# A change to a kernel

A Trainium2 kernel in raw Bass. Each change is traced through the code before it is run; then its result is given, and at the end why.

## The inputs

The reference program's inputs, by name, type and shape:

~~~text
x: float32 [32, 64, 128]
ctx_1024: float32 [32, 64, 128]
fside_BxSx3_0: float32 [32, 64, 3]
L0_attn_gain: float32 []
L0_attn_w_q: float32 [128, 128]
L0_attn_w_k: float32 [128, 128]
L0_attn_w_v: float32 [128, 128]
L0_attn_w_o: float32 [128, 128]
L0_xattn_Wq: float32 [128, 128]
L0_xattn_bq: float32 [128]
L0_xattn_Wk: float32 [128, 128]
L0_xattn_bk: float32 [128]
L0_xattn_Wv: float32 [128, 128]
L0_xattn_bv: float32 [128]
L0_xattn_Wo: float32 [128, 128]
L0_xattn_bo: float32 [128]
L0_ffn_w_gate: int32 [384, 128]
L0_ffn_w_up: int32 [384, 128]
L0_ffn_w_down: int32 [128, 384]
L1_attn_w_q: float32 [128, 128]
L1_attn_s_q: float32 []
L1_attn_b_q: float32 [128]
L1_attn_w_k: float32 [128, 128]
L1_attn_s_k: float32 []
L1_attn_b_k: float32 [128]
L1_attn_w_v: float32 [128, 128]
L1_attn_s_v: float32 []
L1_attn_b_v: float32 [128]
L1_attn_w_o: float32 [128, 128]
L1_attn_s_o: float32 []
L1_attn_b_o: float32 [128]
L1_xattn_Wq: float32 [128, 128]
L1_xattn_bq: float32 [128]
L1_xattn_Wk: float32 [128, 128]
L1_xattn_bk: float32 [128]
L1_xattn_Wv: float32 [128, 128]
L1_xattn_bv: float32 [128]
L1_xattn_Wo: float32 [128, 128]
L1_xattn_bo: float32 [128]
L1_xattn_P: float32 [16, 16]
L1_ffn_w_gate: float32 [384, 128]
L1_ffn_w_up: float32 [384, 128]
L1_ffn_w_down: float32 [128, 384]
L2_attn_w_attn: float32 [128, 384]
L2_attn_w_proj: float32 [128, 128]
L2_xattn_ln_m_g: float32 [128]
L2_xattn_ln_m_b: float32 [128]
L2_xattn_ln_l_g: float32 [128]
L2_xattn_ln_l_b: float32 [128]
L2_xattn_Wq: float32 [128, 1024]
L2_xattn_Wkv: float32 [128, 2048]
L2_xattn_Wout: float32 [1024, 128]
L2_ffn_base_w: float32 [128, 128]
L2_ffn_base_b: float32 [128]
L2_ffn_lora_A: float32 [8, 128, 16]
L2_ffn_lora_B: float32 [8, 16, 128]
L2_ffn_router_w: float32 [8, 128]
L2_ffn_router_b: float32 [8]
L3_attn_Wq: float32 [128, 128]
L3_attn_Wk: float32 [128, 128]
L3_attn_Wv: float32 [128, 128]
L3_attn_conv_q: float32 [128, 4]
L3_attn_conv_k: float32 [128, 4]
L3_attn_conv_v: float32 [128, 4]
L3_attn_Wb: float32 [128, 4]
L3_attn_fir_s: float32 [128, 3]
L3_attn_fir_m: float32 [128, 15]
L3_attn_fir_l: float32 [128, 64]
L3_attn_gW1: float32 [2688, 256]
L3_attn_gb1: float32 [256]
L3_attn_gW2: float32 [256, 20]
L3_attn_gb2: float32 [20]
L3_attn_log_tau: float32 [4]
L3_attn_eps_logit: float32 [4, 5]
L3_attn_norm_w: float32 [32]
L3_attn_Wo: float32 [128, 128]
L3_xattn_Wq: float32 [128, 128]
L3_xattn_bq: float32 [128]
L3_xattn_Wk: float32 [128, 128]
L3_xattn_bk: float32 [128]
L3_xattn_Wv: float32 [128, 128]
L3_xattn_bv: float32 [128]
L3_xattn_Wo: float32 [128, 128]
L3_xattn_bo: float32 [128]
L3_ffn_router_w: float32 [128, 8]
L3_ffn_w1: float32 [8, 128, 128]
L3_ffn_w2: float32 [8, 128, 128]
L3_ffn_shared_gate_up: float32 [128, 256]
L3_ffn_shared_down: float32 [128, 128]
L3_ffn_shared_gate_w: float32 [128, 1]
~~~

## The kernel

This version passes the check below. Parts that the changes do not touch are left out, as marked.

~~~python
from contextlib import ExitStack
import numpy as np
import concourse.bass as bass
from concourse import mybir
ALU = mybir.AluOpType
ACT = mybir.ActivationFunctionType
AX = mybir.AxisListType.X
F32 = mybir.dt.float32
I32 = mybir.dt.int32
P = 128
SEQ = 64
B = 32
NTOK = B * SEQ
NT = NTOK // P
NS = 2
TS = 2
ST = TS * P
SQ = ST // SEQ
NITER = NT // (NS * TS)
H, HD = 16, 8
GR = 4
H2, D2 = 16, 64
KV2 = 2 * SEQ
HID = 384
NE = 8
RND = 1.5 * 2.0 ** 23
ARENA = 8704
PERIODS = np.geomspace(0.01, 1.0, 4).astype(np.float32)
INV_FREQ = (2.0 * np.pi / PERIODS).astype(np.float32)
PI_A, PI_B = 6.28125, 0.0019340515136718750
PI_C = float(2 * np.pi - PI_A - PI_B)
# ... lines 32 to 51 left out
    rows = np.arange(8)[:, None]
# ... lines 53 to 64 left out
def offsets(widths):
    at, n = {}, 0
    for name, w in widths:
        at[name] = (n, w)
        n += w
    return at, n
CONST_W = [(n, a.shape[1]) for n, a in constants().items()]
A_W = [("L0a_gain", 1)] + [(f"L0x_{n}", w) for n, w in (("Wq", P), ("Wk", P), ("Wv", P), ("Wo", P), ("bq", 1),
# ... lines 73 to 77 left out
RAW_W = [("L0a_w", 4 * P), ("L1f_w", 9 * P)]
C_W = [("L2a_w", 3 * P), ("L2a_Wo", P), ("L2x_mg", 1), ("L2x_mb", 1), ("L2x_lg", 1), ("L2x_lb", 1),
# ... lines 80 to 86 left out
NSTAT = 20 * 256
CONST, NCONST = offsets(CONST_W)
AW, NAW = offsets(A_W)
RAW, NRAW = offsets(RAW_W)
CW, NCW = offsets(C_W)
class Line:
    def __init__(self, sem, label, known):
        self.sem, self.label, self.known, self.made, self.n = sem, label, known, {}, 0
    def up(self, name=None):
        self.n += 1
        if name:
            assert name not in self.made, name
            self.made[name] = self.n
        return self.sem, 1
    def at(self, name):
        return self.sem, self.known.get((self.label, name), 1)
    def now(self):
        return self.sem, self.n
class Stream:
    def __init__(self, sems, label, known):
        self.pe, self.act, self.dve, self.pool = (Line(s, (label, n), known) for n, s in enumerate(sems))
        self.lines = (self.pe, self.act, self.dve, self.pool)
    def made(self):
        return {(line.label, name): n for line in self.lines for name, n in line.made.items()}
def bc(ap, axis, n):
    u = ap.unsqueeze(axis)
    shape = list(u.shape)
    shape[axis] = n
    return u.to_broadcast(shape)
def take_turns(programs):
    left = list(programs)
    steps = 0
    while left:
        for p in list(left):
            if next(p, "end") == "end":
                left.remove(p)
        steps += 1
    return steps
def decoder(nc, x, ctx_in, coords, const_d, aw_d, raw_d, intw_d, cw_d, stat_d, out, known):
    es = ExitStack()
    with es:
        def sb(name, shape, dt=F32):
            return es.enter_context(nc.sbuf_tensor(name, shape, dt))
        def sem(name):
            return es.enter_context(nc.semaphore(name))
        X = sb("X", [P, NT, P])
        CT = sb("CT", [P, NTOK])
        CN = sb("CN", [P, NTOK])
        ROT = sb("ROT", [P, 2, NTOK])
        XT = ROT[:, 0, :]
        CC = sb("CC", [P, NCONST])
        WA = sb("WA", [P, NAW])
        WC = sb("WC", [P, NCW])
# ... lines 140 to 143 left out
        AR = sb("AR", [P, NS, ARENA])
        MASKS = sb("MASKS", [P, 24])
        SM = sb("SM", [P, 64])
        PR5 = sb("PR5", [P, 44])
        PS = [es.enter_context(nc.psum_tensor(f"PS{s}", [P, 4, 512], F32)) for s in range(NS)]
        T, A, V, G, S = nc.tensor, nc.scalar, nc.vector, nc.gpsimd, nc.sync
        engine_names = ("pe", "act", "dve", "pool")
        main = Stream([sem(f"{e}_main") for e in engine_names], "main", known)
        streams = [Stream([sem(f"{e}_stream{s}") for e in engine_names], s, known)
                   for s in range(NS)]
        for s, st in enumerate(streams):
            st.s, st.ps, st.ar = s, PS[s], AR[:, s, :]
            st.x = sb(f"x{s}", [P, TS, P])
# ... lines 157 to 161 left out
            st.ot = sb(f"ot{s}", [P, ST])
            st.v2 = sb(f"v2{s}", [P, SQ * GR, 2, 32])
            st.bn = sb(f"bn{s}", [P, TS, 6])
            st.mv = sb(f"mv{s}", [P, TS, 2])
# ... lines 166 to 174 left out
        AM = sb("AM", [P, 16])
        SCB = sb("SCB", [P, 16])
        top = sb("top", [1, 1])
        def cc(name):
            o, w = CONST[name]
            return CC[:, o:o + w]
        def wa(name):
            o, w = AW[name]
            return WA[:, o:o + w]
        def wc(name):
            o, w = CW[name]
            return WC[:, o:o + w]
# ... lines 187 to 213 left out
        def all_done():
            lines = [line for st in every for line in st.lines if line.n]
            for eng in (T, A, V, G, S):
                for line in lines:
                    eng.wait_ge(line.sem, line.n)
            sems = [line.sem.num for st in every for line in st.lines]
            assert sems == list(range(sems[0], sems[-1] + 1))
            nc.all_engine_barrier(sems_to_clear=range(sems[0], sems[-1] + 1))
            for st in every:
                names.update(st.made())
                for line in st.lines:
                    line.n = 0
# ... lines 226 to 284 left out
        def vector_masks(o, w, name, scaled):
            v = main.dve
            for k, (bias, scale, mask) in enumerate((("bq", "sq", "parity"), ("bk", "sk", "pair"))):
                for h in range(2):
                    c, mk = o + 4 * k + 2 * h, cc(mask)[:, h:h + 1]
                    if scaled:
                        V.tensor_tensor(MASKS[:, c:c + 1], mk, w(f"{name}_{scale}"), ALU.mult).then_inc(*v.up())
                    else:
                        V.tensor_copy(MASKS[:, c:c + 1], mk).then_inc(*v.up())
                    V.tensor_tensor(MASKS[:, c + 1:c + 2], mk, w(f"{name}_{bias}"), ALU.mult).then_inc(*v.up())
# ... lines 295 to 381 left out
        def pool_norm(st, k):
            g = st.pool
            G.wait_ge(*st.dve.at(f"{k}.var1"))
            G.tensor_scalar(st.sc[:, 0:TS], st.mv[:, :, 1], 1e-5, None, ALU.add).then_inc(*g.up())
            G.wait_ge(*g.now())
            G.tensor_tensor(st.sc[:, 2:2 + TS], st.sc[:, 0:TS], cc("half_neg")[:, 0:TS], ALU.pow).then_inc(
                *g.up(f"{k}.rstd"))
            yield
            yield
        def tensor_norm(st, k):
            yield
            T.wait_ge(*st.dve.at(f"{k}.xn1"))
            for j in range(TS):
                m = T.transpose(st.ps[:, 0, j * P:(j + 1) * P], st.xn[:, j, :], ident)
            m.then_inc(*st.pe.up(f"{k}.xt"))
            yield
        def scalar_norm(st, k):
            yield
            A.wait_ge(*st.pe.at(f"{k}.xt"))
            A.copy(st.xt[:, :], st.ps[:, 0, 0:ST]).then_inc(*st.act.up(f"{k}.xt"))
            yield
        def tensor_values(st, k, src, weight, bank):
            w4_ = weight.rearrange("p (r g n) -> p r g n", r=GR, g=2)
            for q in range(SQ):
                for g in range(2):
                    m = T.matmul(st.ps[64 * g:64 * g + 64, bank, q * SEQ:(q + 1) * SEQ],
                                 lhsT=src[:, q * SEQ:(q + 1) * SEQ], rhs=w4_[:, :, g, :], start=True, stop=True)
            m.then_inc(*st.pe.up(f"{k}.values"))
        def scalar_values(st, k, bank):
            A.wait_ge(*st.pe.at(f"{k}.values"))
            for g in range(2):
                rows = slice(64 * g, 64 * g + 64)
                src_v = st.ps[rows, bank, 0:SQ * SEQ].rearrange("p (n h d) -> p n h d", h=2, d=HD)
                for h in range(2):
                    c = 16 * g + HD * h
                    A.copy(st.v2[rows, :, h, c:c + HD], src_v[:, :, h, :]).then_inc(*st.act.up(f"{k}.values{g}{h}"))
        def vector_softmax(st, k, width, E):
            v = st.dve
            for r in range(GR):
                n = 512 // width
                sc3 = st.ps[:, r, :].rearrange("p (a k) -> p a k", k=width)
                er = E[:, 512 * r:512 * r + 512]
                mx = st.sc[:, 64 + 8 * r:64 + 8 * r + n]
                V.wait_ge(*st.pe.at(f"{k}.scores{r}"))
                V.tensor_reduce(mx, sc3, AX, ALU.max).then_inc(*v.up())
                V.wait_ge(*v.now())
                V.tensor_tensor(er.rearrange("p (a k) -> p a k", k=width), sc3, bc(mx, 2, width),
                                ALU.subtract).then_inc(*v.up(f"{k}.below{r}"))
        def scalar_exps(st, k, E, scale):
            for r in range(GR):
                er = E[:, 512 * r:512 * r + 512]
                A.wait_ge(*st.dve.at(f"{k}.below{r}"))
                A.activation(er, er, ACT.Exp, scale=scale).then_inc(*st.act.up(f"{k}.exps{r}"))
        def tensor_turn(st, k, E):
            for r in range(GR):
                T.wait_ge(*st.act.at(f"{k}.exps{r}"))
                for n in range(4):
                    m = T.transpose(st.ps[:, r, n * P:(n + 1) * P], E[:, (4 * r + n) * P:(4 * r + n + 1) * P], ident)
                m.then_inc(*st.pe.up(f"{k}.turned{r}"))
        def scalar_turn(st, k, AT):
            for r in range(GR):
                A.wait_ge(*st.pe.at(f"{k}.turned{r}"))
                A.copy(AT[:, 512 * r:512 * r + 512], st.ps[:, r, :]).then_inc(*st.act.up(f"{k}.turned{r}"))
        def tensor_weigh(st, k, AT, line, ready):
            out_, sums = st.ps[:, 0, 0:ST], st.ps[:, 0, ST:2 * ST]
            T.wait_ge(*st.act.at(f"{k}.values11"))
            T.wait_ge(*line.at(f"{ready}0"))
            for r in range(GR):
                T.wait_ge(*line.at(f"{ready}{r}"))
                rows = slice(32 * r, 32 * r + 32)
                for q in range(SQ):
                    for h in range(2):
                        o = (r * SQ + q) * P + SEQ * h
                        T.matmul(out_[rows, q * SEQ:(q + 1) * SEQ], lhsT=st.v2[:, q * GR + r, h, :],
                                 rhs=AT[:, o:o + SEQ], start=(h == 0), stop=(h == 1))
                for h in range(2):
                    at_h = AT[:, 512 * r:512 * r + 512].rearrange("p (q h t) -> p q h t", q=SQ, h=2)[:, :, h, :]
                    m = T.matmul(sums[rows, :], lhsT=cc("key_sums")[:, 32 * h:32 * h + 32], rhs=at_h,
                                 start=(h == 0), stop=(h == 1))
            m.then_inc(*st.pe.up(f"{k}.weighed"))
        def vector_weigh(st, k, eps):
            v, rec = st.dve, st.ar[:, 4096:4096 + ST]
            out_, sums = st.ps[:, 0, 0:ST], st.ps[:, 0, ST:2 * ST]
            V.wait_ge(*st.pe.at(f"{k}.weighed"))
            if eps:
                V.tensor_scalar(rec, sums, eps, None, ALU.add).then_inc(*v.up())
                V.wait_ge(*v.now())
                V.reciprocal(rec, rec).then_inc(*v.up())
            else:
                V.reciprocal(rec, sums).then_inc(*v.up())
            V.wait_ge(*v.now())
            V.tensor_tensor(st.ot[:, :], out_, rec, ALU.mult).then_inc(*v.up(f"{k}.weighed"))
        def tensor_project(st, k, weight):
            for j in range(TS):
                m = T.matmul(st.ps[:, 3, j * P:(j + 1) * P], lhsT=st.ot[:, j * P:(j + 1) * P], rhs=weight,
                             start=True, stop=True)
            m.then_inc(*st.pe.up(f"{k}.out"))
        def vector_project(st, k, scale_o, res):
            V.wait_ge(*st.pe.at(f"{k}.out"))
            V.scalar_tensor_tensor(st.x[:, :, :], st.ps[:, 3, 0:ST].rearrange("p (j d) -> p j d", d=P), scale_o, res,
                                   ALU.mult, ALU.add).then_inc(*st.dve.up(f"{k}.x"))
        def tensor_attention(st, k, w, src, mix=False, rope=False):
            ps, ar = st.ps, st.ar
            E, AT = ar[:, 4096:6144], ar[:, 6144:8192]
            yield from tensor_norm(st, k)
            n = [("Wq", st.xt, 0, 0), ("Wk", src, 2, 0)]
            if rope:
                n += [("Wqp", st.xt, 0, ST), ("Wkp", src, 2, ST)]
            T.wait_ge(*st.act.at(f"{k}.xt"))
            for wn, s_, bank, o in n:
                m = T.matmul(ps[:, bank, o:o + ST], lhsT=w(f"{k}_{wn}"), rhs=s_[:, :], start=True, stop=True)
            m.then_inc(*st.pe.up(f"{k}.qk"))
            tensor_values(st, k, src, w(f"{k}_Wv"), 1)
            yield
            if mix:
                qp = ar[:, 0:16 * ST].rearrange("p (q g t) -> p q g t", q=SQ, g=H)
                kf = AT[:, ST:2 * ST]
                T.wait_ge(*st.act.at(f"{k}.values11"))
                for r in range(GR):
                    T.wait_ge(*st.dve.at(f"{k}.qp{(3, 4, 11, 12)[r]}"))
                    if r in (1, 3):
                        T.wait_ge(*st.act.at(f"{k}.qp{(0, 7, 0, 15)[r]}"))
                    for q in range(SQ):
                        for g in (2 * r, 2 * r + 1):
                            o = q * P + (g % 2) * SEQ
                            for h in range(2):
                                m = T.matmul(ps[64 * h:64 * h + 64, r, o:o + SEQ], lhsT=qp[:, q, 2 * g + h, :],
                                             rhs=kf[:, q * SEQ:(q + 1) * SEQ], start=True, stop=True)
                    m.then_inc(*st.pe.up(f"{k}.scores{r}"))
            else:
                qm = ar[:, 0:2 * ST].rearrange("p (q h t) -> p q h t", q=SQ, h=2)
                km = ar[:, 2 * ST:4 * ST].rearrange("p (q h t) -> p q h t", q=SQ, h=2)
                T.wait_ge(*st.act.at(f"{k}.operands" if rope else f"{k}.values11"))
                T.wait_ge(*st.dve.at(f"{k}.operands"))
                for r0 in (0, 2):
                    for q in range(SQ):
                        for r in (r0, r0 + 1):
                            rows = slice(32 * r, 32 * r + 32)
                            m = T.matmul(ps[:, r, q * P:(q + 1) * P], lhsT=qm[rows, q, :, :], rhs=km[rows, q, :, :],
                                         start=True, stop=True)
                            if q == SQ - 1:
                                m.then_inc(*st.pe.up(f"{k}.scores{r}"))
            yield
            tensor_turn(st, k, E)
            yield
            tensor_weigh(st, k, AT, st.act, f"{k}.turned")
            yield
            T.wait_ge(*st.act.at(f"{k}.biased"))
            tensor_project(st, k, w(f"{k}_Wo"))
            yield
        def scalar_attention(st, k, w, masks=None, mix=None, rope=False, scale_v=1.0):
            ps, ar, a = st.ps, st.ar, st.act
            E, AT = ar[:, 4096:6144], ar[:, 6144:8192]
            yield from scalar_norm(st, k)
            A.wait_ge(*st.pe.at(f"{k}.qk"))
            if mix is not None:
                qf, kf = AT[:, 0:ST], AT[:, ST:2 * ST]
                qp = ar[:, 0:16 * ST].rearrange("p (q g t) -> p q g t", q=SQ, g=H)
                A.activation(kf, ps[:, 2, 0:ST], ACT.Identity, bias=w(f"{k}_bk")).then_inc(*a.up())
                scalar_values(st, k, 1)
                A.wait_ge(*st.dve.at(f"{k}.qf"))
                for g in range(H):
                    if g % 8 >= 5:
                        A.activation(qp[:, :, g, :], qf.rearrange("p (q t) -> p q t", q=SQ), ACT.Copy,
                                     scale=mix[:, g:g + 1]).then_inc(*a.up(f"{k}.qp{g}"))
            else:
                km = ar[:, 2 * ST:4 * ST].rearrange("p (q h t) -> p q h t", q=SQ, h=2)
                if rope:
                    rq = ar[:, 4 * ST:8 * ST].rearrange("p (c n t) -> p c n t", c=2, n=2)
                    qm = ar[:, 0:2 * ST].rearrange("p (q h t) -> p q h t", q=SQ, h=2)
                    scalar_values(st, k, 1)
                    A.wait_ge(*st.dve.at(f"{k}.rotated"))
                    for n, (dst, mask) in enumerate(((qm, "parity"), (km, "pair"))):
                        A.activation(dst[:, :, 1, :], rq[:, 0, n, :].rearrange("p (q t) -> p q t", q=SQ), ACT.Copy,
                                     scale=cc(mask)[:, 1:2]).then_inc(*a.up(f"{k}.operands" if n else None))
                else:
                    for h in range(2):
                        o = masks + 4 + 2 * h
                        A.activation(km[:, :, h, :], ps[:, 2, 0:ST].rearrange("p (q t) -> p q t", q=SQ), ACT.Identity,
                                     scale=MASKS[:, o:o + 1], bias=MASKS[:, o + 1:o + 2]).then_inc(*a.up())
                    scalar_values(st, k, 1)
            yield
            scalar_exps(st, k, E, float(1 / np.sqrt(np.float32(HD))))
            yield
            scalar_turn(st, k, AT)
            yield
# ... lines 568 to 572 left out
        def vector_attention(st, k, w, masks=None, mix=None, rope=None, scale_o=1.0):
            ps, ar, v = st.ps, st.ar, st.dve
            E, AT = ar[:, 4096:6144], ar[:, 6144:8192]
# ... lines 576 to 586 left out
            else:
                qm = ar[:, 0:2 * ST].rearrange("p (q h t) -> p q h t", q=SQ, h=2)
                km = ar[:, 2 * ST:4 * ST].rearrange("p (q h t) -> p q h t", q=SQ, h=2)
                if rope is not None:
                    rq = ar[:, 4 * ST:8 * ST].rearrange("p (c n t) -> p c n t", c=2, n=2)
                    for c, biases in enumerate((("bq", "bk"), ("bqp", "bkp"))):
                        for n, bias in enumerate(biases):
                            V.scalar_tensor_tensor(rq[:, c, n, :], ps[:, 2 * n, c * ST:(c + 1) * ST], w(f"{k}_{bias}"),
                                                   rope[:, c, :], ALU.add, ALU.mult).then_inc(*v.up())
# ... lines 596 to 598 left out
                    V.wait_ge(*v.now())
                    for n, (dst, mask) in enumerate(((qm, "parity"), (km, "pair"))):
                        V.tensor_scalar(dst[:, :, 0, :], rq[:, 0, n, :].rearrange("p (q t) -> p q t", q=SQ),
                                        cc(mask)[:, 0:1], None, ALU.mult).then_inc(*v.up(f"{k}.operands" if n else None))
                else:
                    for h in range(2):
                        o = masks + 2 * h
                        V.tensor_scalar(qm[:, :, h, :], ps[:, 0, 0:ST].rearrange("p (q t) -> p q t", q=SQ),
                                        MASKS[:, o:o + 1], MASKS[:, o + 1:o + 2], ALU.mult, ALU.add).then_inc(
                            *v.up(f"{k}.operands" if h else None))
# ... lines 609 to 617 left out
        def pool_attention(st, k, w):
            yield from pool_norm(st, k)
            G.tensor_tensor(st.xb[:, :, :], st.x[:, :, :], bc(w(f"{k}_bo"), 1, TS), ALU.add).then_inc(
                *st.pool.up(f"{k}.xb"))
            for _ in range(5):
                yield
        def tensor_l0_attention(st):
# ... lines 625 to 638 left out
            for q in range(SQ):
                rows = slice(SEQ * (q % 2), SEQ * (q % 2) + SEQ)
                m = T.matmul(ps[:, q % 2, (q // 2) * P:(q // 2 + 1) * P], lhsT=qf[rows, q // 2, 0:P],
                             rhs=qf[rows, q // 2, P:2 * P], start=True, stop=True)
            m.then_inc(*st.pe.up(f"{k}.scores"))
            yield
            T.wait_ge(*st.dve.at(f"{k}.shares"))
# ... lines 646 to 651 left out
            for q in range(SQ):
                rows = slice(SEQ * (q % 2), SEQ * (q % 2) + SEQ)
                m = T.matmul(ps[rows, 2, (q // 2) * P:(q // 2 + 1) * P], lhsT=vt[:, q * SEQ:(q + 1) * SEQ],
                             rhs=mm[:, q * P:(q + 1) * P], start=True, stop=True)
# ... lines 656 to 688 left out
        def vector_l0_attention(st):
# ... lines 690 to 709 left out
            yield
            V.wait_ge(*st.pe.at(f"{k}.scores"))
            V.tensor_tensor(g4, ps[:, 0:2, 0:2 * P].rearrange("p a (b n) -> p a b n", b=2),
                            bc(bc(cc("head_bias"), 1, 2), 1, 2), ALU.add).then_inc(*v.up())
# ... lines 714 to 732 left out
        def pool_l0_attention(st):
            yield from pool_norm(st, "L0a")
            for _ in range(5):
                yield
# ... lines 737 to 753 left out
        def scalar_l0_ffn(st):
            k = "L0f"
            gate = st.ps[:, 0:2, :].rearrange("p b n -> p (b n)")[:, 0:3 * ST]
            yield from scalar_norm(st, k)
            A.wait_ge(*st.pe.at(f"{k}.hidden"))
            A.activation(st.ar[:, 0:3 * ST], gate, ACT.Tanh, scale=0.5).then_inc(*st.act.up(f"{k}.tanh"))
            yield
            yield
# ... lines 762 to 776 left out
        def pool_l0_ffn(st):
            yield from pool_norm(st, "L0f")
            yield
            yield
        def tensor_part_a(st, i):
            yield
            yield from tensor_l0_attention(st)
            yield from tensor_attention(st, "L0x", wa, st.ct)
            yield from tensor_l0_ffn(st)
            yield from tensor_attention(st, "L1a", wa, st.xt)
            yield from tensor_attention(st, "L1x", wa, st.ct, mix=True)
            yield from tensor_norm(st, "L1f")
            yield
# ... lines 790 to 820 left out
        def pool_part_a(st, i):
            yield
            yield from pool_l0_attention(st)
            yield from pool_attention(st, "L0x", wa)
            yield from pool_l0_ffn(st)
            yield from pool_attention(st, "L1a", wa)
            yield from pool_attention(st, "L1x", wa)
            yield from pool_norm(st, "L1f")
            yield
# ... lines 830 to 836 left out
        U = flat[:, 0:6144].rearrange("p (k n) -> p k n", k=3)
        Gt = flat[:, 6144:12288].rearrange("p (k n) -> p k n", k=3)
        XQ = [flat[:, 12288 + 512 * n:12800 + 512 * n] for n in range(2)]
        TH = [flat[:, 13312 + 1536 * n:14848 + 1536 * n].rearrange("p (k n) -> p k n", k=3) for n in range(2)]
        NC = 4
        CH = NTOK // NC
        XY = mybir.AxisListType.XY
        bank = [PS[n // 4][:, n % 4, :] for n in range(8)]
        def chunk(t, c):
            return t[:, :, c * CH:(c + 1) * CH]
        def tensor_scale(name, col, after=None):
            p, v = main.pe, main.dve
            if after:
                T.wait_ge(*v.at(f"{after}.scale"))
            T.wait_ge(*v.at(f"{name}.most"))
            T.transpose(bank[7][0:1, 0:P], col, ident).then_inc(*p.up(f"{name}.row"))
            T.wait_ge(*v.at(f"{name}.top"))
            T.matmul(bank[7][:, P:P + 1], lhsT=cc("one_row")[0:1, :], rhs=top[:, :], start=True, stop=True).then_inc(
                *p.up(f"{name}.top"))
        def vector_scale(name, dst, factor=None):
            p, v = main.pe, main.dve
            V.wait_ge(*p.at(f"{name}.row"))
            V.tensor_reduce(top[:, :], bank[7][0:1, 0:P], AX, ALU.max).then_inc(*v.up(f"{name}.top"))
            V.wait_ge(*p.at(f"{name}.top"))
            if factor is None:
                V.tensor_scalar(SCB[:, dst:dst + 1], bank[7][:, P:P + 1], float(1 / 32767.0), 1e-12, ALU.mult,
                                ALU.max).then_inc(*v.up())
            else:
                V.tensor_scalar(SCB[:, dst:dst + 1], bank[7][:, P:P + 1], factor, float(1 / 32767.0), ALU.mult,
                                ALU.mult).then_inc(*v.up())
                V.wait_ge(*v.now())
                V.tensor_scalar(SCB[:, dst:dst + 1], SCB[:, dst:dst + 1], 1e-12, None, ALU.max).then_inc(*v.up())
            V.wait_ge(*v.now())
            V.reciprocal(SCB[:, dst + 1:dst + 2], SCB[:, dst:dst + 1]).then_inc(*v.up(f"{name}.scale"))
        def tensor_l1_ffn():
            p, a, v = main.pe, main.act, main.dve
# ... lines 873 to 882 left out
            tensor_scale("up", AM[:, 9:10])
            tensor_scale("gate", AM[:, 10:11], after="up")
            for n in range(4):
# ... lines 886 to 891 left out
                T.wait_ge(*a.at(f"angles{n}"))
                for c, sel in enumerate(("cos_sel", "sin_sel")):
                    T.matmul(bank[2 + 2 * (n % 2) + c], lhsT=cc(sel)[0:8, :], rhs=rot8, start=True, stop=True).then_inc(
                        *p.up(f"rotation{n}{c}"))
# ... lines 896 to 906 left out
        def scalar_l1_ffn():
# ... lines 908 to 935 left out
            for c in range(NC):
                A.activation(chunk(Gt, c), chunk(Gt, c), ACT.Identity, scale=SCB[:, 10:11], bias=cc("round")).then_inc(
                    *a.up(f"product{c}"))
        def vector_most(dst, c):
            V.tensor_reduce(AM[:, dst:dst + 1], c, XY, ALU.max, apply_absolute_value=True).then_inc(*main.dve.up())
        def vector_l1_ffn():
            p, a, v = main.pe, main.act, main.dve
# ... lines 943 to 1003 left out
                xs = X[:, 4 * c:4 * c + 4, :]
                V.wait_ge(*p.at(f"out{c}"))
                V.scalar_tensor_tensor(xs, bank[c].rearrange("p (t d) -> p t d", d=P), SCB[:, 8:9], xs, ALU.mult,
                                       ALU.add).then_inc(*v.up())
        def scalar_prepare_c():
            a = main.act
            A.wait_ge(wc_there, 16)
            A.activation(PR5[:, 4:24], wc("L3a_eps"), ACT.Tanh, scale=0.5).then_inc(*a.up("paths.tanh"))
            A.activation(SM[:, 0:4], wc("L3a_tau"), ACT.Abs).then_inc(*a.up())
            A.wait_ge(*a.now())
            A.activation(SM[:, 0:4], SM[:, 0:4], ACT.Exp, scale=-1.0).then_inc(*a.up())
            A.wait_ge(*a.now())
            A.activation(SM[:, 0:4], SM[:, 0:4], ACT.Ln, bias=1.0).then_inc(*a.up("paths.log"))
        def vector_prepare_c():
            a, v, ta = main.act, main.dve, SM[:, 0:4]
            V.wait_ge(*a.at("paths.log"))
            V.scalar_tensor_tensor(ta, wc("L3a_tau"), 0.0, ta, ALU.max, ALU.add).then_inc(*v.up())
            V.tensor_scalar(PR5[:, 4:24], PR5[:, 4:24], 0.1, 0.1, ALU.mult, ALU.add).then_inc(*v.up())
            V.wait_ge(*v.now())
            V.tensor_scalar(ta, ta, 0.5, None, ALU.add).then_inc(*v.up())
            V.tensor_reduce(PR5[:, 28:32], PR5[:, 4:24].rearrange("p (h c) -> p h c", c=5), AX, ALU.add).then_inc(*v.up())
            V.wait_ge(*v.now())
            V.reciprocal(PR5[:, 0:4], ta).then_inc(*v.up())
            V.tensor_scalar(PR5[:, 24:28], PR5[:, 28:32], -1.0, 1.0, ALU.mult, ALU.add).then_inc(*v.up())
        tensor_l1_ffn()
        scalar_l1_ffn()
        scalar_prepare_c()
        vector_l1_ffn()
        vector_prepare_c()
        all_done()
        def tensor_l2_attention(st):
            k, ps, ar = "L2a", st.ps, st.ar
            w = wc("L2a_w")
            dst = ar[:, 1024:2048].rearrange("p (k q h t) -> p k q h t", k=2, q=SQ, h=2)
            yield from tensor_norm(st, k)
            T.wait_ge(*st.act.at(f"{k}.xt"))
            for n in range(2):
                m = T.matmul(ps[:, 0, n * ST:(n + 1) * ST], lhsT=w[:, n * P:(n + 1) * P], rhs=st.xt[:, :],
                             start=True, stop=True)
            m.then_inc(*st.pe.up(f"{k}.qk"))
            tensor_values(st, k, st.xt, w[:, 2 * P:3 * P], 1)
            yield
            T.wait_ge(*st.act.at(f"{k}.keys"))
            T.wait_ge(*st.dve.at(f"{k}.queries"))
            for r0 in (0, 2):
                for q in range(SQ):
                    for r in (r0, r0 + 1):
                        rows = slice(32 * r, 32 * r + 32)
                        m = T.matmul(ps[:, r, q * P:(q + 1) * P], lhsT=dst[rows, 1, q, :, :], rhs=dst[rows, 0, q, :, :],
                                     start=True, stop=True)
                        if q == SQ - 1:
                            m.then_inc(*st.pe.up(f"{k}.scores{r}"))
            yield
            tensor_weigh(st, k, ar[:, 6144:8192], st.dve, f"{k}.masked")
            yield
            T.wait_ge(*st.dve.at(f"{k}.weighed"))
            tensor_project(st, k, wc("L2a_Wo"))
            yield
        def scalar_l2_attention(st):
            k, ps, ar, a = "L2a", st.ps, st.ar, st.act
            lo, f = ar[:, 0:512], ar[:, 512:1024]
            dst = ar[:, 1024:2048].rearrange("p (k q h t) -> p k q h t", k=2, q=SQ, h=2)
            yield from scalar_norm(st, k)
            scalar_values(st, k, 1)
            A.wait_ge(*st.dve.at(f"{k}.low"))
            A.activation(lo, lo, ACT.Exp).then_inc(*a.up(f"{k}.exps"))
            A.wait_ge(*st.dve.at(f"{k}.features"))
            for h in range(2):
                A.activation(dst[:, 1, :, h, :], f[:, ST:2 * ST].rearrange("p (q t) -> p q t", q=SQ), ACT.Copy,
                             scale=cc("pair")[:, h:h + 1]).then_inc(*a.up(f"{k}.keys" if h else None))
            for _ in range(4):
                yield
        def vector_l2_attention(st):
            k, ps, ar, v = "L2a", st.ps, st.ar, st.dve
            lo, f = ar[:, 0:512], ar[:, 512:1024]
            dst = ar[:, 1024:2048].rearrange("p (k q h t) -> p k q h t", k=2, q=SQ, h=2)
            AT = ar[:, 6144:8192]
            yield from vector_norm(st, k)
            V.wait_ge(*st.pe.at(f"{k}.qk"))
            V.tensor_scalar(lo, ps[:, 0, :], 0.0, None, ALU.min).then_inc(*v.up(f"{k}.low"))
            V.wait_ge(*st.act.at(f"{k}.exps"))
            V.scalar_tensor_tensor(f, ps[:, 0, :], 0.0, lo, ALU.max, ALU.add).then_inc(*v.up(f"{k}.features"))
            V.wait_ge(*v.now())
            for h in range(2):
                V.tensor_scalar(dst[:, 0, :, h, :], f[:, 0:ST].rearrange("p (q t) -> p q t", q=SQ),
                                cc("parity")[:, h:h + 1], None, ALU.mult).then_inc(*v.up(f"{k}.queries" if h else None))
            yield
            for r in range(GR):
                V.wait_ge(*st.pe.at(f"{k}.scores{r | 1}"))
                V.tensor_tensor(AT[:, 512 * r:512 * r + 512].rearrange("p (n k) -> p n k", k=P),
                                ps[:, r, :].rearrange("p (q k) -> p q k", k=P), bc(cc("causal"), 1, SQ),
                                ALU.mult).then_inc(*v.up(f"{k}.masked{r}"))
            yield
            vector_weigh(st, k, 1e-6)
            yield
            vector_project(st, k, 1.0, st.x[:, :, :])
            yield
        def pool_l2_attention(st):
            yield from pool_norm(st, "L2a")
            for _ in range(4):
                yield
        def cross_parts(st):
            ar = st.ar
            qB = ar[:, 0:2048].rearrange("p (c q h t) -> p c q h t", c=8, q=2, h=2)
            kf = ar[:, 2048:4096]
            vB = ar[:, 4096:4096 + 2 * H2 * (D2 + 1)].rearrange("p (q n) -> p q n", q=2)
            return qB, kf, vB, ar[:, 6400:8448], ar[:, 2048:4096]
        def tensor_l2_cross(st):
            ps = st.ps
            qB, kf, vB, E, AT = cross_parts(st)
            kB = kf.rearrange("p (c n) -> p c n", c=8)
            O, OT = E[:, 0:1024], E[:, 1024:2048]
            yield from tensor_norm(st, "L2x")
            yield
            T.wait_ge(*st.dve.at("L2x.xn_second1"))
            for j in range(TS):
                m = T.transpose(ps[:, 0, j * P:(j + 1) * P], st.xn[:, j, :], ident)
            m.then_inc(*st.pe.up("L2x.latents"))
            yield
            for half in range(TS):
                k = f"L2x{half}"
                q0 = 2 * half
                kvt = st.kvt[:, q0:q0 + 2, :]
                T.wait_ge(*st.act.at("L2x.latents"))
                if half:
                    T.wait_ge(*st.dve.at("L2x0.x"))
                for c in range(8):
                    m = T.matmul(ps[:, c // 4, (c % 4) * P:(c % 4 + 1) * P], lhsT=wc("L2x_Wq")[:, c * P:(c + 1) * P],
                                 rhs=kvt[:, :, SEQ:KV2], start=True, stop=True)
                m.then_inc(*st.pe.up(f"{k}.queries"))
                for q in range(2):
                    b0 = 2 - 2 * q
                    if q:
# ... lines 1137 to 1142 left out
                yield
                for n, b0 in enumerate((2, 0)):
                    T.wait_ge(*st.act.at(f"{k}.values{n}"))
                    for c in range(4):
                        m = T.matmul(ps[:, b0 + c // 2, (c % 2) * 256:(c % 2) * 256 + 256],
                                     lhsT=wc("L2x_Wkv")[:, (4 * n + c) * P:(4 * n + c + 1) * P], rhs=kvt,
                                     start=True, stop=True)
                    m.then_inc(*st.pe.up(f"{k}.keys{n}"))
                yield
                T.wait_ge(*st.dve.at(f"{k}.keys0"))
                T.wait_ge(*st.act.at(f"{k}.keys1"))
                for q in range(2):
                    for c in range(8):
                        m = T.matmul(ps[:, 2 * q + c // 4, (c % 4) * P:(c % 4 + 1) * P], lhsT=qB[:, c, q, :, :],
                                     rhs=kB[:, c, q * KV2:(q + 1) * KV2], start=True, stop=True)
                        if c % 4 == 3:
                            m.then_inc(*st.pe.up(f"{k}.scores{2 * q + c // 4}"))
                yield
                tensor_turn(st, k, E)
# ... lines 1162 to 1284 left out
                V.tensor_tensor(ties, ties, bc(cc("before").rearrange("p (e j) -> p e j", e=NE), 1, TS),
                                ALU.mult).then_inc(*v.up())
# ... lines 1287 to 1314 left out
        def scalar_l2_ffn(st):
            k = "L2f"
            lg = st.sc[:, 8:24].rearrange("p (j e) -> p j e", j=TS)
            yield from scalar_norm(st, k)
            A.wait_ge(*st.dve.at(f"{k}.below"))
            A.activation(lg, lg, ACT.Exp).then_inc(*st.act.up(f"{k}.exps"))
            yield
            A.wait_ge(*st.pe.at(f"{k}.shares_t"))
            A.copy(st.ar[:, ST:2 * ST], st.ps[:, 0, 0:ST]).then_inc(*st.act.up(f"{k}.shares_t"))
            yield
            yield
# ... lines 1326 to 1364 left out
        def pool_l2_ffn(st):
            k = "L2f"
            yield from pool_norm(st, k)
            G.tensor_tensor(st.xb[:, :, :], st.x[:, :, :], bc(wc("L2f_bb"), 1, TS), ALU.add).then_inc(
                *st.pool.up(f"{k}.xb"))
            for _ in range(3):
                yield
        FILTERS = ((3, 0), (15, 3), (64, 18))
        TAPS = [(tap, n) for tap in range(64) for n in range(3) if tap < FILTERS[n][0]]
        class Delta:
            def __init__(self, st):
                ar, sc, ps, D0 = st.ar, st.sc, st.ps, 3072
                self.s3, self.fir = ar[:, 0:768], ar[:, 768:1536]
                self.q_t, self.k_t, self.v_t = (ar[:, k * ST:(k + 1) * ST] for k in range(3))
                self.paths = ar[:, 1536:2816].rearrange("p (j c n) -> p j c n", j=TS, c=5)
                self.bv = ar[:, 2816:3072].rearrange("p (j n) -> p j n", j=TS)
# ... lines 1381 to 1385 left out
                def blocks(k, base):
                    return ar[:, D0 + base + 256 * k:D0 + base + 256 * k + 256].rearrange("p (n k) -> p n k", k=32)
                self.gram, self.g32 = blocks(0, 1280), blocks(1, 1280)
                self.tc, self.ttc, self.pc, self.wv = (blocks(k, 4096) for k in range(4))
                self.yv, self.zv = self.pc, self.tc
                self.up = [blocks(k, 0) for k in range(5)]
                self.lt = ar[:, D0 + 2048:D0 + 2560].rearrange("p (n k) -> p n k", k=SEQ)
                self.bank = [ps[:, k, 0:256].rearrange("p (n k) -> p n k", k=32) for k in range(3)]
                self.pr, self.p4 = ar[:, D0:D0 + 1280], ar[:, 1536:2816].rearrange("p (n d) -> p n d", d=32)
                self.sT, self.hg = ar[0:80, D0 + 1280:D0 + 1280 + ST], ar[:, D0 + 1536:D0 + 2048]
                self.o, self.sq2 = ar[:, D0 + 2048:D0 + 2304], ar[:, D0 + 2304:D0 + 2560]
                self.quarters = [slice(32 * b, 32 * b + 32) for b in range(4)]
        def tensor_l3_attention(st):
            k, ps, sc, d = "L3a", st.ps, st.sc, Delta(st)
            p, a, v = st.pe, st.act, st.dve
            def products(name, bank, lhs, rhs, pair=0):
                for n in range(8):
                    for b, rows in enumerate(d.quarters):
                        src = d.quarters[b ^ pair]
                        m = T.matmul(ps[rows, bank, n * 32:(n + 1) * 32], lhsT=lhs[src, n, :], rhs=rhs(src, n),
                                     start=True, stop=True)
                m.then_inc(*p.up(name))
            yield from tensor_norm(st, k)
            T.wait_ge(*a.at(f"{k}.xt"))
            for n in range(3):
                T.matmul(ps[:, n // 2, (n % 2) * ST:(n % 2 + 1) * ST], lhsT=wc("L3a_w")[:, n * P:(n + 1) * P],
                         rhs=st.xt[:, :], start=True, stop=True)
            for j in range(TS):
                m = T.matmul(ps[:, 2, j * 4:j * 4 + 4], lhsT=st.xt[:, j * P:(j + 1) * P], rhs=wc("L3a_Wb"),
                             start=True, stop=True)
            m.then_inc(*p.up(f"{k}.qkv"))
            yield
            T.wait_ge(*a.at(f"{k}.squares"))
            for n in range(2):
                for j in range(TS):
                    m = T.matmul(ps[:, 2, 16 + (n * TS + j) * 4:16 + (n * TS + j) * 4 + 4],
                                 lhsT=d.acc[:, n * ST + j * P:n * ST + (j + 1) * P], rhs=cc("headsel"),
                                 start=True, stop=True)
            m.then_inc(*p.up(f"{k}.norms"))
            for j in range(TS):
                m = T.transpose(ps[:, 3, j * P:(j + 1) * P], d.v_t[:, j * P:(j + 1) * P], ident)
            m.then_inc(*p.up(f"{k}.v_tokens"))
            yield
            T.wait_ge(*a.at(f"{k}.path4"))
            T.wait_ge(*v.at(f"{k}.bv"))
            for j in range(TS):
                for h, feats in enumerate(d.quarters):
                    for b, rows in enumerate(d.quarters):
                        t0, t1 = j * P + 32 * b, j * P + 32 * (b ^ 1 if b % 2 == 0 else b)
                        for o, t in ((0, t0), (64, t1)):
                            m = T.matmul(ps[rows, h, o + j * 32:o + j * 32 + 32], lhsT=d.k_t[feats, t0:t0 + 32],
                                         rhs=d.k_t[feats, t:t + 32], start=True, stop=True)
                    for g in range(2):
                        t = j * P + 64 * g
                        m = T.matmul(ps[64 * g:64 * g + 64, h, 128 + j * SEQ:128 + (j + 1) * SEQ],
                                     lhsT=d.k_t[feats, t:t + SEQ], rhs=d.q_t[feats, t:t + SEQ], start=True, stop=True)
            m.then_inc(*p.up(f"{k}.grams"))
            yield
            T.wait_ge(*v.at(f"{k}.local"))
            T.wait_ge(*a.at(f"{k}.g32"))
            for n in range(1, 5):
                T.wait_ge(*st.pool.at(f"{k}.up{n}"))
                T.wait_ge(*v.at(f"{k}.inverse{n - 1}"))
                products(f"{k}.up{n}", 0, d.up[n], lambda src, n: d.tc[src, n, :])
                T.wait_ge(*v.at(f"{k}.scaled{n}"))
                if n < 4:
                    products(f"{k}.step{n}", 1, d.ttc, lambda src, n: d.pc[src, n, :])
                else:
                    products(f"{k}.step{n}", 2, d.pc, lambda src, n: d.ttc[src, n, :])
                yield
            T.wait_ge(*v.at(f"{k}.inverse4"))
            products(f"{k}.y", 0, d.ttc, lambda src, n: d.bv[src, n % TS, 32 * (n // TS):32 * (n // TS) + 32])
            yield
            T.wait_ge(*v.at(f"{k}.y"))
            products(f"{k}.z", 1, d.g32, lambda src, n: d.yv[src, n, :], pair=1)
            yield
            T.wait_ge(*v.at(f"{k}.z"))
            products(f"{k}.w", 2, d.ttc, lambda src, n: d.zv[src, n, :])
            yield
            T.wait_ge(*v.at(f"{k}.w"))
            for n in range(8):
                for b, rows in enumerate(d.quarters):
                    keys = slice(64 * (b // 2), 32 * b + 32)
                    m = T.matmul(ps[rows, 0, n * 32:(n + 1) * 32], lhsT=d.lt[keys, n, 32 * (b % 2):32 * (b % 2) + 32],
                                 rhs=d.wv[keys, n, :], start=True, stop=True)
            m.then_inc(*p.up(f"{k}.delta"))
            yield
            T.wait_ge(*v.at(f"{k}.path3"))
            for j in range(TS):
                for n in range(3):
                    m = T.transpose(ps[:, j, n * P:(n + 1) * P], d.fir[:, n * ST + j * P:n * ST + (j + 1) * P], ident)
            m.then_inc(*p.up(f"{k}.filtered"))
            yield
            T.wait_ge(*v.at(f"{k}.moments"))
            for j in range(TS):
                m = T.transpose(ps[0:80, 0, j * P:(j + 1) * P], sc[:, 320 + 80 * j:400 + 80 * j], ident)
            m.then_inc(*p.up(f"{k}.moments"))
            yield
            T.wait_ge(*a.at(f"{k}.moments"))
            for c in range(2):
                T.matmul(ps[:, 1, c * ST:(c + 1) * ST], lhsT=wc("L3a_gW1")[:, c * P:(c + 1) * P], rhs=st.xt[:, :],
                         start=True, stop=False)
                m = T.matmul(ps[:, 1, c * ST:(c + 1) * ST], lhsT=G1S[0:80, c * P:(c + 1) * P], rhs=d.sT,
                             start=False, stop=True)
            m.then_inc(*p.up(f"{k}.hidden"))
            yield
            T.wait_ge(*a.at(f"{k}.gelu"))
            for j in range(TS):
                for c in range(2):
                    m = T.matmul(ps[:, 2, j * 32:j * 32 + 20], lhsT=d.hg[:, c * ST + j * P:c * ST + (j + 1) * P],
                                 rhs=wc("L3a_gW2")[:, c * 20:(c + 1) * 20], start=(c == 0), stop=(c == 1))
            m.then_inc(*p.up(f"{k}.logits"))
            yield
            T.wait_ge(*v.at(f"{k}.mixture"))
            for j in range(TS):
                m = T.transpose(ps[:, 3, j * P:(j + 1) * P], d.o[:, j * P:(j + 1) * P], ident)
            m.then_inc(*p.up(f"{k}.mixture_t"))
            yield
            T.wait_ge(*a.at(f"{k}.mixture_t"))
            for j in range(TS):
                m = T.matmul(ps[:, 3, ST + j * P:ST + (j + 1) * P], lhsT=st.ot[:, j * P:(j + 1) * P], rhs=wc("L3a_Wo"),
                             start=True, stop=True)
            m.then_inc(*p.up(f"{k}.out"))
            yield
        def scalar_l3_attention(st):
            k, ps, sc, d = "L3a", st.ps, st.sc, Delta(st)
            p, a, v, g = st.pe, st.act, st.dve, st.pool
            yield from scalar_norm(st, k)
            A.wait_ge(*p.at(f"{k}.qkv"))
# ... lines 1515 to 1570 left out
        def vector_l3_attention(st):
# ... lines 1572 to 1619 left out
            V.wait_ge(*a.at(f"{k}.g32"))
            V.tensor_tensor(d.lt.rearrange("p (h j) k -> p h j k", h=4),
                            ps[:, :, 128:256].rearrange("p h (j k) -> p h j k", j=TS),
                            bc(bc(cc("within"), 1, TS), 1, 4), ALU.mult).then_inc(*v.up(f"{k}.local"))
# ... lines 1624 to 1655 left out
            V.wait_ge(*p.at(f"{k}.w"))
            V.tensor_tensor(d.wv, d.yv, d.bank[2], ALU.subtract).then_inc(*v.up(f"{k}.w"))
            yield
            taps(done + 26, len(TAPS))
# ... lines 1660 to 1851 left out
        def pool_l3_ffn(st):
            yield from pool_norm(st, "L3f")
            for _ in range(5):
                yield
        def tensor_part_c(st, i):
            yield
            yield from tensor_l2_attention(st)
            yield from tensor_l2_cross(st)
            yield from tensor_l2_ffn(st)
            yield from tensor_l3_attention(st)
            yield from tensor_attention(st, "L3x", wc, st.ct, rope=True)
            yield from tensor_l3_ffn(st)
        def scalar_part_c(st, i):
            cols = bass.ds(i * (NS * ST) + st.s * ST, ST)
            A.copy(st.ct[:, :], CT[:, cols]).then_inc(*st.act.up())
            A.copy(st.kvt[:, :, 0:SEQ], CN[:, cols].rearrange("p (q t) -> p q t", q=SQ)).then_inc(*st.act.up())
            yield
            yield from scalar_l2_attention(st)
            yield from scalar_l2_cross(st)
            yield from scalar_l2_ffn(st)
            yield from scalar_l3_attention(st)
            yield from scalar_attention(st, "L3x", wc, rope=True)
            yield from scalar_l3_ffn(st)
# ... lines 1875 to 1888 left out
        def pool_part_c(st, i):
            yield
            yield from pool_l2_attention(st)
            yield from pool_l2_cross(st)
            yield from pool_l2_ffn(st)
            yield from pool_l3_attention(st)
            yield from pool_attention(st, "L3x", wc)
            yield from pool_l3_ffn(st)
# ... lines 1897 to 1904 left out
def kernel(**inputs):
# ... lines 1906 to 1909 left out
    def rows(vec):
        return np.broadcast_to(np.reshape(vec, (1, -1)), (P, np.size(vec)))
    def col(vec):
        return np.reshape(vec, (P, 1))
    def chunks(a):
        return a.reshape(-1, P, a.shape[1]).transpose(1, 0, 2).reshape(P, -1)
    def pack(table, widths):
        parts = [table[n] for n, _ in widths]
        for p_, (n, w) in zip(parts, widths):
            assert p_.shape == (P, w), (n, p_.shape, w)
        return np.ascontiguousarray(np.concatenate(parts, axis=1))
# ... lines 1921 to 1968 left out
    for _ in range(2):
        nc = bacc.Bacc("TRN2", target_bir_lowering=False, num_devices=1)
        aps = [nc.dram_tensor(n, a.shape, mybir.dt.from_np(a.dtype), kind="ExternalInput").ap() for n, a in arrays.items()]
        out = nc.dram_tensor("out_0", (NTOK, P), F32, kind="ExternalOutput").ap()
# ... lines 1973 to 1976 left out
~~~

## The check

Each version is built for the chip and then run in the instruction-level simulator with its race detector on. The run must end, and the outputs must be finite and agree with the reference within bounds. A version can fail by a data race, a semaphore race, a deadlock, NaN or inf, wrong values, a read of memory that it has not written, or a refusal by the build. The simulator fills memory that was never written with NaN and refuses most reads of bytes that still belong to an earlier tile. The race detector takes semaphore waits and drains, with what follows from them, as order. Queue order serves between TensorE's matmuls and transposes, except in the row-tile case below; on another engine it does not order a compute instruction's write after an earlier compute instruction's read, whatever the distance. It also counts as data races, when nothing orders them, two engines on one PSUM bank and 32-partition quadrant, reads included; two matmuls from different row tiles of one tiling mode into one bank and quadrant; and two Pool instructions in which different Q7 cores both read or both write the same 16 partitions, the cores being counted from each operand's start partition. A wait on an engine's compute instruction covers its earlier compute instructions. Most reads of SBUF or PSUM bytes last written under another tensor's name are refused, padding included.

## Change 1, to the kernel above

~~~diff
--- before.py
+++ after.py
@@ -448,13 +448,16 @@
             T.wait_ge(*line.at(f"{ready}0"))
             for r in range(GR):
                 T.wait_ge(*line.at(f"{ready}{r}"))
-                rows = slice(32 * r, 32 * r + 32)
-                for q in range(SQ):
-                    for h in range(2):
+            for q in range(SQ):
+                for h in range(2):
+                    for r in range(GR):
+                        rows = slice(32 * r, 32 * r + 32)
                         o = (r * SQ + q) * P + SEQ * h
                         T.matmul(out_[rows, q * SEQ:(q + 1) * SEQ], lhsT=st.v2[:, q * GR + r, h, :],
                                  rhs=AT[:, o:o + SEQ], start=(h == 0), stop=(h == 1))
-                for h in range(2):
+            for h in range(2):
+                for r in range(GR):
+                    rows = slice(32 * r, 32 * r + 32)
                     at_h = AT[:, 512 * r:512 * r + 512].rearrange("p (q h t) -> p q h t", q=SQ, h=2)[:, :, h, :]
                     m = T.matmul(sums[rows, :], lhsT=cc("key_sums")[:, 32 * h:32 * h + 32], rhs=at_h,
                                  start=(h == 0), stop=(h == 1))
@@ -513,14 +516,13 @@
                 km = ar[:, 2 * ST:4 * ST].rearrange("p (q h t) -> p q h t", q=SQ, h=2)
                 T.wait_ge(*st.act.at(f"{k}.operands" if rope else f"{k}.values11"))
                 T.wait_ge(*st.dve.at(f"{k}.operands"))
-                for r0 in (0, 2):
-                    for q in range(SQ):
-                        for r in (r0, r0 + 1):
-                            rows = slice(32 * r, 32 * r + 32)
-                            m = T.matmul(ps[:, r, q * P:(q + 1) * P], lhsT=qm[rows, q, :, :], rhs=km[rows, q, :, :],
-                                         start=True, stop=True)
-                            if q == SQ - 1:
-                                m.then_inc(*st.pe.up(f"{k}.scores{r}"))
+                for q in range(SQ):
+                    for r in range(GR):
+                        rows = slice(32 * r, 32 * r + 32)
+                        m = T.matmul(ps[:, r, q * P:(q + 1) * P], lhsT=qm[rows, q, :, :], rhs=km[rows, q, :, :],
+                                     start=True, stop=True)
+                        if q == SQ - 1:
+                            m.then_inc(*st.pe.up(f"{k}.scores{r}"))
             yield
             tensor_turn(st, k, E)
             yield
@@ -1045,14 +1047,13 @@
             yield
             T.wait_ge(*st.act.at(f"{k}.keys"))
             T.wait_ge(*st.dve.at(f"{k}.queries"))
-            for r0 in (0, 2):
-                for q in range(SQ):
-                    for r in (r0, r0 + 1):
-                        rows = slice(32 * r, 32 * r + 32)
-                        m = T.matmul(ps[:, r, q * P:(q + 1) * P], lhsT=dst[rows, 1, q, :, :], rhs=dst[rows, 0, q, :, :],
-                                     start=True, stop=True)
-                        if q == SQ - 1:
-                            m.then_inc(*st.pe.up(f"{k}.scores{r}"))
+            for q in range(SQ):
+                for r in range(GR):
+                    rows = slice(32 * r, 32 * r + 32)
+                    m = T.matmul(ps[:, r, q * P:(q + 1) * P], lhsT=dst[rows, 1, q, :, :], rhs=dst[rows, 0, q, :, :],
+                                 start=True, stop=True)
+                    if q == SQ - 1:
+                        m.then_inc(*st.pe.up(f"{k}.scores{r}"))
             yield
             tensor_weigh(st, k, ar[:, 6144:8192], st.dve, f"{k}.masked")
             yield
@@ -1089,7 +1090,7 @@
                                 cc("parity")[:, h:h + 1], None, ALU.mult).then_inc(*v.up(f"{k}.queries" if h else None))
             yield
             for r in range(GR):
-                V.wait_ge(*st.pe.at(f"{k}.scores{r | 1}"))
+                V.wait_ge(*st.pe.at(f"{k}.scores{r}"))
                 V.tensor_tensor(AT[:, 512 * r:512 * r + 512].rearrange("p (n k) -> p n k", k=P),
                                 ps[:, r, :].rearrange("p (q k) -> p q k", k=P), bc(cc("causal"), 1, SQ),
                                 ALU.mult).then_inc(*v.up(f"{k}.masked{r}"))
@@ -1433,9 +1434,11 @@
                     for b, rows in enumerate(d.quarters):
                         t0, t1 = j * P + 32 * b, j * P + 32 * (b ^ 1 if b % 2 == 0 else b)
                         for o, t in ((0, t0), (64, t1)):
-                            m = T.matmul(ps[rows, h, o + j * 32:o + j * 32 + 32], lhsT=d.k_t[feats, t0:t0 + 32],
-                                         rhs=d.k_t[feats, t:t + 32], start=True, stop=True)
-                    for g in range(2):
+                            T.matmul(ps[rows, h, o + j * 32:o + j * 32 + 32], lhsT=d.k_t[feats, t0:t0 + 32],
+                                     rhs=d.k_t[feats, t:t + 32], start=True, stop=True)
+            for j in range(TS):
+                for g in range(2):
+                    for h, feats in enumerate(d.quarters):
                         t = j * P + 64 * g
                         m = T.matmul(ps[64 * g:64 * g + 64, h, 128 + j * SEQ:128 + (j + 1) * SEQ],
                                      lhsT=d.k_t[feats, t:t + SEQ], rhs=d.q_t[feats, t:t + SEQ], start=True, stop=True)
@@ -1464,10 +1467,10 @@
             yield
             T.wait_ge(*v.at(f"{k}.w"))
             for n in range(8):
-                for b, rows in enumerate(d.quarters):
-                    keys = slice(64 * (b // 2), 32 * b + 32)
-                    m = T.matmul(ps[rows, 0, n * 32:(n + 1) * 32], lhsT=d.lt[keys, n, 32 * (b % 2):32 * (b % 2) + 32],
-                                 rhs=d.wv[keys, n, :], start=True, stop=True)
+                for g in range(2):
+                    rows = slice(64 * g, 64 * g + 64)
+                    m = T.matmul(ps[rows, 0, n * 32:(n + 1) * 32], lhsT=d.lt[rows, n, :], rhs=d.wv[rows, n, :],
+                                 start=True, stop=True)
             m.then_inc(*p.up(f"{k}.delta"))
             yield
             T.wait_ge(*v.at(f"{k}.path3"))
~~~

### Trace

**Step 1. The hunks, in order.** Here SQ=4, GR=4, ST=256, TS=2.
- `tensor_weigh`: the four `ready{r}` waits come first; the matmul loops become (q, h, r) and (h, r). Touches PSUM bank 0, `st.v2`, `AT`, `key_sums`.
- `tensor_attention`, non-mix: the score loops become (q, r) over four row groups. Touches banks 0 to 3 and the names `scores0..3`.
- `tensor_l2_attention`: the same on `dst`.
- `vector_l2_attention`: the wait `scores{r | 1}` becomes `scores{r}`.
- `tensor_l3_attention` grams: the g matmuls leave the (j, h) body for their own (j, g, h) loop. Touches banks 0 to 3.
- `tensor_l3_attention` delta: four matmuls per n with 32 output rows become two with 64, reading `d.lt[rows, n, :]` and `d.wv[rows, n, :]`, into bank 0.

**Step 2. `tensor_weigh`, accumulation bits.** Quadrant r of bank 0 receives `out_[rows, q*64:(q+1)*64]`. The first trips are now (q0,h0) for r=0,1,2,3 with start=True, then (q0,h1) for r=0,1,2,3 with start=False. Four groups are open in one bank at once. Does the start of r=1 clear the bits of r=0 before the h=1 matmul of r=0? The Trainium skill's PSUM page gives the zero region as the 2 KiB bank times the 32-partition quadrants written, and states that groups in different quadrants of one bank are independent. Each output here has M=32 and starts at 32r, exactly one quadrant. Seen from quadrant 0 alone, the sequence is q0h0 start, q0h1 add, q1h0 start, up to q3h1 add, then sums h0 start, sums h1 add. Within a quadrant no start falls between a group's two halves. The start of q1h0 clears bits only, and q0's sum is finished by then. The sums start at column 256 likewise clears finished groups. The result is the same additions in the same order.

**Step 3. `tensor_weigh`, row tiles and waits.** Do neighbours from different row tiles share a bank and quadrant? `st.v2[:, ...]`, `AT[:, ...]` and `cc("key_sums")` all span 128 partitions, so every matmul uses all rows and queue order serves. Indices: q=3, r=3, h=1 gives o=(3*4+3)*128+64=1984, ending at 2048, inside `AT`. All four `ready` waits precede the first read, hence every slice of `AT` is written. Bank 0 had a reader in `scalar_turn` or the masked multiply for r=0, covered by `ready0`. The last matmul, h=1 r=3, carries `weighed`.

**Step 4. Can the hoisted waits deadlock?** `turned{r}` comes from `scalar_turn`, which waits only on `pe.turned{r}` from `tensor_turn`, issued before the weigh segment. `masked{r}` waits on `pe.scores{r}`, also earlier. Neither depends on any weigh matmul, and the old body already needed `ready3` before its end. No cycle arises.

**Step 5. Scores in `tensor_attention`.** lhsT and rhs are `qm[rows, ...]`, `km[rows, ...]` with K=32 at 32r, so r is a row tile. The output is `ps[:, r, q*128:(q+1)*128]`, all quadrants of bank r. Trips: q0 writes banks 0,1,2,3 at columns 0:128; q2 writes 256:384; q3 writes 384:512 and increments `scores0..3` in that order. Does any bank receive two row tiles? Bank index equals row-tile index, so none does. The older contents, q in bank 0, values in bank 1 and k in bank 2, are released by the waits on `operands` and, with or without rope, an ACT count at or beyond the value copies: in the non-rope branch `scalar_values` follows the k copies; in the rope branch it precedes `operands`. Both waits still stand above the loop.

**Step 6. Is `scores0` complete when signalled?** At q=3, r=0, row tile 0's earlier trips q0 to q2 precede it, and the TensorE page says matmuls complete in program order. Semaphore increments come in the order 0,1,2,3, the same order as their counts, so `known` names the same positions. `vector_softmax` then reads bank 0 while TensorE may write banks 1 to 3; those are different banks. Its E, arena 4096:6144, is disjoint from `qm` and `km` at 0:1024. `tensor_turn` rewrites bank r only after `exps{r}`, which follows the subtraction that read bank r.

**Step 7. L2a scores and the weakened vector wait.** The TensorE loop has the same shape: bank r, row tile r. For r=0 the vector engine formerly waited until `scores1`; now it waits for `scores0`. What did the stronger wait protect? The instruction reads `ps[:, 0, :]` and `causal` and writes `AT` 0:512, arena 6144:6656. All four matmuls into bank 0 precede `scores0`. Those still outstanding read `dst`, arena 1024:2048, and write banks 1, 2 and 3. r=2 waits for `scores2` and reads bank 2; r=1 and r=3 are unchanged. No byte lay between `scores0` and `scores1` that this instruction needs. The wait closes for each bank.

**Step 8. Grams.** For head h, both families take `d.k_t[feats, ...]` at partitions 32h, row tile h, into bank h. First loop: j=0, h=0, b=0 writes quadrant 0 columns 0:32 and 64:96; j=1 writes 32:64 and 96:128. Second loop: j=0, g=0 writes rows 0:64 columns 128:192 for h=0..3; the last trip j=1, g=1, h=3 writes rows 64:128 columns 192:256. No columns overlap, all are start=True and stop=True, nothing accumulates, so a cleared bit costs nothing. `m` is now bound only in the second loop, and its last value is the final matmul, which carries `grams`; earlier ones finish before it by program order.

**Step 9. Delta, placement.** g=0 uses K rows 0:64 and writes quadrants 0 and 1 of bank 0; g=1 uses rows 64:128 and writes quadrants 2 and 3. Do two row tiles meet in one quadrant? Quadrants 0 and 1 only see row tile 0, quadrants 2 and 3 only row tile 64. For n=7 the columns are 224:256. The previous user of bank 0, the `y` products, is read before `v.y`, far before the waited `v.w`.

**Step 10. Delta, new bytes.** Formerly b=0 read keys 0:32 for queries 0:32, and b=1 keys 0:64 for queries 32:64. The new read adds keys 32:64 with queries 0:32, and likewise 96:128. Who writes `d.lt` there? The `local` multiply fills `d.lt` on all 128 partitions and 8×64 columns from `ps[:, :, 128:256]`, every element of which the grams loop writes. `d.lt`, arena 5120:5632, is apart from `up` (3072:4352), `g32` (4608:4864) and `tc..wv` (7168:8192). `d.wv` is fully written under `v.w`. So the operands are initialised and ordered.

**Step 11. Delta, values.** The added terms equal `lt[key>=32, query<32]` times `wv`. They vanish only if `within` is zero there. `constants` is left out. The old b=1 and b=3 products already took whole 32×32 diagonal blocks, so the mask must zero individual later keys for a causal result; a 64-column mask called `within` fits a per-chunk triangle, whose off-block is zero too. Zero times a finite `wv` adds nothing. This stays a point the printed lines do not fully show.

**Step 12. Weighing.** No race, cycle or unwritten read has appeared. The bit handling with four open groups in bank 0 is closed by one quadrant per r. The riskiest new access is `d.lt[rows, n, :]`; its bytes are closed by the `local` multiply over all of `d.lt`, its values by the `within` mask. The forecast is a pass, with wrong values from that mask as the remaining risk.

Verdict before the run: it passes the check (chance of passing: 90 in 100).

### Result

The version passed the check. It also gave the right result on a Trainium2 chip.

## Why change 1 passed

A near version failed with a data race:

~~~text
PsumBankConflict: PSUM bank conflict (core 0): PE WRITE(PS0) and the earlier PE WRITE(PS0) both use PSUM bank 0, partitions 32-63, and nothing orders them: the earlier instruction is PE instruction #4343 and engine PE is only synchronized with PE instructions through #4309. PSUM collision: two Tensor Engine matmuls from different row tiles (stationary operands at SBUF partitions 0 and 32, tiling mode 32x32) write the same PSUM bank quadrant (partitions 32-63 and 32-63) without ordering. The PE array runs different row tiles of one tiling mode concurrently; on trn2 this is NRT error 1004 (PSUM_COLLISION) at 4 or more fp32 columns per matmul and silently wrong sums at 1-2 columns.
[cut]
~~~

From that version to this one:

~~~diff
--- before.py
+++ after.py
@@ -1468,8 +1468,8 @@
             T.wait_ge(*v.at(f"{k}.w"))
             for n in range(8):
-                for b, rows in enumerate(d.quarters):
-                    for keys in d.quarters[b - b % 2:b + 1]:
-                        m = T.matmul(ps[rows, 0, n * 32:(n + 1) * 32], lhsT=d.lt[keys, n, 32 * (b % 2):32 * (b % 2) + 32],
-                                     rhs=d.wv[keys, n, :], start=(keys.start % 64 == 0), stop=(keys == rows))
+                for g in range(2):
+                    rows = slice(64 * g, 64 * g + 64)
+                    m = T.matmul(ps[rows, 0, n * 32:(n + 1) * 32], lhsT=d.lt[rows, n, :], rhs=d.wv[rows, n, :],
+                                 start=True, stop=True)
             m.then_inc(*p.up(f"{k}.delta"))
             yield
~~~

The easiest place to break was the delta product in `tensor_l3_attention`. The rule comes from the check's text and the message, and the Trainium skill's PSUM page agrees: two matmuls from different row tiles of one tiling mode must not write one PSUM bank and quadrant unordered.

The near version ran `for keys in d.quarters[b - b % 2:b + 1]`. For b=1 it wrote `ps[32:64, 0, ...]` first from keys 0:32, then from keys 32:64. Those are row tiles 0 and 32 in 32x32 tiling, on bank 0, partitions 32-63, exactly as the message says.

Here `rows = slice(64 * g, 64 * g + 64)` makes one matmul contract all 64 keys. Quadrants 0 and 1 are written only from start 0, quadrants 2 and 3 only from start 64. Since each is `start=True, stop=True`, nothing accumulates across row tiles. The kernel before the change was protected by `keys = slice(64 * (b // 2), 32 * b + 32)`, again one matmul per output quadrant.

The widened read is covered by the `local` multiply, which writes all of `d.lt`. The values need `within` to be zero on the added block; its contents are left out, and the passing run agrees with that. The reordered scores and grams keep bank index equal to row-tile index, and `tensor_weigh` contracts all 128 partitions.

The trace in hindsight. Step 9 decided it: it asked whether two row tiles meet in one quadrant and closed that with g=0 on quadrants 0 and 1, g=1 on 2 and 3. That is the fault of the near version.

Step 11 rests on the left-out `constants`: that `within` is zero for keys 32:64 against queries 0:32 was inferred from the name and the causal purpose. The simulator's agreement with the reference and the correct chip result settle that doubt for the tested inputs. Step 2's four open groups in bank 0, one per quadrant, are also borne out by the chip result.

To carry over. When a TensorE product is split or merged along its contraction partitions, or its loops are reordered, list for each PSUM bank and quadrant the start partitions of the stationary operands that write it; two different ones of one tiling mode need ordering. When the contraction widens, also check that the added terms are written and are zero.
